# Ordering of the next image's group-mean matmul against the other users of its PSUM bank in the attention schedule

A Trainium2 kernel in raw Bass, reviewed for correctness before it was run.

## The reference

~~~python
import numpy as np
import jax
import jax.numpy as jnp
def _softmax(x, axis=-1):
    return jax.nn.softmax(x, axis=axis)
def _gelu(x):
    return jax.nn.gelu(x, approximate=True)
def _silu(x):
    return jax.nn.silu(x)
def _sigmoid(x):
    return jax.nn.sigmoid(x)
def _layernorm(x, axis=-1, eps=1e-5):
    m = jnp.mean(x, axis=axis, keepdims=True)
    v = jnp.var(x, axis=axis, keepdims=True)
    return (x - m) / jnp.sqrt(v + eps)
def _scatter_add(tgt, idx, src, axis=0):
    return tgt.at[idx].add(src)
def _segment_sum(src, seg, n):
    return jax.ops.segment_sum(src, seg, n)
kernel_name = 'mk_conv_seq_d2_conv_nchw128_4f1c5e'
def setup_inputs(seed: int = 0):
    np.random.seed(seed)
    _w = jnp.asarray
    def _rec_inputs():
        import jax
        import jax.numpy as jnp
        _gk = jax.random.key(seed)
        x = -0.0005207 + 1.001 * jax.random.normal(jax.random.fold_in(_gk, 1), (4, 128, 64, 64), jnp.float32)
        return x
    x = _rec_inputs()
    def _L0_conv_setup():
        import jax, jax.numpy as jnp
        import numpy as np
        NUM_GROUPS = 32
        EPS = 1e-05
        def group_norm(x, w, b):
            B, C, H, W = x.shape
            xg = x.reshape(B, NUM_GROUPS, -1)
            mean = jnp.mean(xg, axis=-1, keepdims=True)
            var = jnp.var(xg, axis=-1, keepdims=True)
            h = ((xg - mean) * jax.lax.rsqrt(var + EPS)).reshape(B, C, H, W)
            return h * w[None, :, None, None] + b[None, :, None, None]
        key = jax.random.key(seed)
        ks = jax.random.split(key, 3)
        B, C, H, W = (4, 128, 64, 64)
        x = jax.random.normal(ks[0], (B, C, H, W), dtype=jnp.float32)
        norm_w = jnp.ones((C,), jnp.float32)
        norm_b = jnp.zeros((C,), jnp.float32)
        qkv_w = jax.random.normal(ks[1], (3 * C, C), dtype=jnp.float32) * C ** (-0.5)
        qkv_b = jnp.zeros((3 * C,), jnp.float32)
        proj_w = jax.random.normal(ks[2], (C, C), dtype=jnp.float32) * C ** (-0.5)
        proj_b = jnp.zeros((C,), jnp.float32)
        return {'x': x, 'norm_w': norm_w, 'norm_b': norm_b, 'qkv_w': qkv_w, 'qkv_b': qkv_b, 'proj_w': proj_w, 'proj_b': proj_b}
    _L0_conv_all = _L0_conv_setup()
    _L0_conv_in = {k: v for k, v in _L0_conv_all.items() if k in ('norm_w', 'norm_b', 'qkv_w', 'qkv_b', 'proj_w', 'proj_b', )}
    del _L0_conv_all
    def _L1_conv_setup():
        import jax, jax.numpy as jnp
        import numpy as np
        def conv2d(x, w, stride=1, padding=1):
            return jax.lax.conv_general_dilated(x, w, (stride, stride), [(padding, padding)] * 2, dimension_numbers=('NCHW', 'OIHW', 'NCHW'))
        def batchnorm(x, g, b, eps=1e-05):
            m = x.mean(axis=(0, 2, 3), keepdims=True)
            v = x.var(axis=(0, 2, 3), keepdims=True)
            return g[None, :, None, None] * (x - m) * jax.lax.rsqrt(v + eps) + b[None, :, None, None]
        def deform_conv(x, offset, w):
            B, C, H, W = x.shape
            N = 9
            xp = jnp.pad(x, ((0, 0), (0, 0), (1, 1), (1, 1)))
            Hp, Wp = (H + 2, W + 2)
            dn = jnp.arange(-1, 2, dtype=x.dtype)
            pn_x = jnp.repeat(dn, 3)
            pn_y = jnp.tile(dn, 3)
            off = offset.transpose(0, 2, 3, 1)
            px = jnp.arange(1, H + 1, dtype=x.dtype)[None, :, None, None] + pn_x + off[..., :N]
            py = jnp.arange(1, W + 1, dtype=x.dtype)[None, None, :, None] + pn_y + off[..., N:]
            px = jnp.clip(px, 0, Hp - 1)
            py = jnp.clip(py, 0, Wp - 1)
            fx = jnp.floor(jax.lax.stop_gradient(px))
            fy = jnp.floor(jax.lax.stop_gradient(py))
            x0 = jnp.clip(fx, 0, Hp - 1)
            x1 = jnp.clip(fx + 1, 0, Hp - 1)
            y0 = jnp.clip(fy, 0, Wp - 1)
            y1 = jnp.clip(fy + 1, 0, Wp - 1)
            xf = xp.reshape(B, C, Hp * Wp)
            def gather(ix, iy):
                idx = (ix * Wp + iy).astype(jnp.int32).reshape(B, 1, -1)
                return jnp.take_along_axis(xf, idx, axis=2).reshape(B, C, H, W, N)
            g_lt = ((1 + (x0 - px)) * (1 + (y0 - py)))[:, None]
            g_rb = ((1 - (x1 - px)) * (1 - (y1 - py)))[:, None]
            g_lb = ((1 + (x0 - px)) * (1 - (y1 - py)))[:, None]
            g_rt = ((1 - (x1 - px)) * (1 + (y0 - py)))[:, None]
            xo = g_lt * gather(x0, y0) + g_rb * gather(x1, y1) + g_lb * gather(x0, y1) + g_rt * gather(x1, y0)
            xo = xo.reshape(B, C, H, W, 3, 3).transpose(0, 1, 2, 4, 3, 5).reshape(B, C, H * 3, W * 3)
            return jax.lax.conv_general_dilated(xo, w, (3, 3), 'VALID', dimension_numbers=('NCHW', 'OIHW', 'NCHW'))
        key = jax.random.key(seed)
        ks = jax.random.split(key, 4)
        B, Cin, P, H, W = (16, 128, 128, 56, 56)
        return {'x': jax.random.normal(ks[0], (B, Cin, H, W), jnp.float32), 'w1': jax.random.normal(ks[1], (P, Cin, 3, 3), jnp.float32) * 0.05, 'g1': jnp.ones((P,), jnp.float32), 'b1': jnp.zeros((P,), jnp.float32), 'w_off': jax.random.normal(ks[2], (18, P, 3, 3), jnp.float32) * 0.01, 'b_off': jnp.zeros((18,), jnp.float32), 'w2': jax.random.normal(ks[3], (P, P, 3, 3), jnp.float32) * 0.05, 'g2': jnp.ones((P,), jnp.float32), 'b2': jnp.zeros((P,), jnp.float32)}
    _L1_conv_all = _L1_conv_setup()
    _L1_conv_in = {k: v for k, v in _L1_conv_all.items() if k in ('w1', 'g1', 'b1', 'w_off', 'b_off', 'w2', 'g2', 'b2', )}
    del _L1_conv_all
    return {
        "x": x,
        "L0_conv_norm_w": _L0_conv_in["norm_w"],
        "L0_conv_norm_b": _L0_conv_in["norm_b"],
        "L0_conv_qkv_w": _L0_conv_in["qkv_w"],
        "L0_conv_qkv_b": _L0_conv_in["qkv_b"],
        "L0_conv_proj_w": _L0_conv_in["proj_w"],
        "L0_conv_proj_b": _L0_conv_in["proj_b"],
        "L1_conv_w1": _L1_conv_in["w1"],
        "L1_conv_g1": _L1_conv_in["g1"],
        "L1_conv_b1": _L1_conv_in["b1"],
        "L1_conv_w_off": _L1_conv_in["w_off"],
        "L1_conv_b_off": _L1_conv_in["b_off"],
        "L1_conv_w2": _L1_conv_in["w2"],
        "L1_conv_g2": _L1_conv_in["g2"],
        "L1_conv_b2": _L1_conv_in["b2"],
    }
def reference(x, L0_conv_norm_w, L0_conv_norm_b, L0_conv_qkv_w, L0_conv_qkv_b, L0_conv_proj_w, L0_conv_proj_b, L1_conv_w1, L1_conv_g1, L1_conv_b1, L1_conv_w_off, L1_conv_b_off, L1_conv_w2, L1_conv_g2, L1_conv_b2):
    import jax
    import jax.numpy as jnp
    def _L0_conv_ref(x, norm_w, norm_b, qkv_w, qkv_b, proj_w, proj_b):
        import jax, jax.numpy as jnp
        import numpy as np
        NUM_GROUPS = 32
        EPS = 1e-05
        def group_norm(x, w, b):
            B, C, H, W = x.shape
            xg = x.reshape(B, NUM_GROUPS, -1)
            mean = jnp.mean(xg, axis=-1, keepdims=True)
            var = jnp.var(xg, axis=-1, keepdims=True)
            h = ((xg - mean) * jax.lax.rsqrt(var + EPS)).reshape(B, C, H, W)
            return h * w[None, :, None, None] + b[None, :, None, None]
        B, C, H, W = x.shape
        N = H * W
        scale = C ** (-0.5)
        h = group_norm(x, norm_w, norm_b)
        qkv = jnp.einsum('bchw,dc->bdhw', h, qkv_w) + qkv_b[None, :, None, None]
        q, k, v = jnp.split(qkv.reshape(B, 3 * C, N), 3, axis=1)
        attn = jax.nn.softmax(jnp.einsum('bcn,bcm->bnm', q, k) * scale, axis=-1)
        out = jnp.einsum('bnm,bcm->bcn', attn, v).reshape(B, C, H, W)
        out = jnp.einsum('bchw,dc->bdhw', out, proj_w) + proj_b[None, :, None, None]
        return x + out
    def _L1_conv_ref(x, w1, g1, b1, w_off, b_off, w2, g2, b2):
        import jax, jax.numpy as jnp
        import numpy as np
        def conv2d(x, w, stride=1, padding=1):
            return jax.lax.conv_general_dilated(x, w, (stride, stride), [(padding, padding)] * 2, dimension_numbers=('NCHW', 'OIHW', 'NCHW'))
        def batchnorm(x, g, b, eps=1e-05):
            m = x.mean(axis=(0, 2, 3), keepdims=True)
            v = x.var(axis=(0, 2, 3), keepdims=True)
            return g[None, :, None, None] * (x - m) * jax.lax.rsqrt(v + eps) + b[None, :, None, None]
        def deform_conv(x, offset, w):
            B, C, H, W = x.shape
            N = 9
            xp = jnp.pad(x, ((0, 0), (0, 0), (1, 1), (1, 1)))
            Hp, Wp = (H + 2, W + 2)
            dn = jnp.arange(-1, 2, dtype=x.dtype)
            pn_x = jnp.repeat(dn, 3)
            pn_y = jnp.tile(dn, 3)
            off = offset.transpose(0, 2, 3, 1)
            px = jnp.arange(1, H + 1, dtype=x.dtype)[None, :, None, None] + pn_x + off[..., :N]
            py = jnp.arange(1, W + 1, dtype=x.dtype)[None, None, :, None] + pn_y + off[..., N:]
            px = jnp.clip(px, 0, Hp - 1)
            py = jnp.clip(py, 0, Wp - 1)
            fx = jnp.floor(jax.lax.stop_gradient(px))
            fy = jnp.floor(jax.lax.stop_gradient(py))
            x0 = jnp.clip(fx, 0, Hp - 1)
            x1 = jnp.clip(fx + 1, 0, Hp - 1)
            y0 = jnp.clip(fy, 0, Wp - 1)
            y1 = jnp.clip(fy + 1, 0, Wp - 1)
            xf = xp.reshape(B, C, Hp * Wp)
            def gather(ix, iy):
                idx = (ix * Wp + iy).astype(jnp.int32).reshape(B, 1, -1)
                return jnp.take_along_axis(xf, idx, axis=2).reshape(B, C, H, W, N)
            g_lt = ((1 + (x0 - px)) * (1 + (y0 - py)))[:, None]
            g_rb = ((1 - (x1 - px)) * (1 - (y1 - py)))[:, None]
            g_lb = ((1 + (x0 - px)) * (1 - (y1 - py)))[:, None]
            g_rt = ((1 - (x1 - px)) * (1 + (y0 - py)))[:, None]
            xo = g_lt * gather(x0, y0) + g_rb * gather(x1, y1) + g_lb * gather(x0, y1) + g_rt * gather(x1, y0)
            xo = xo.reshape(B, C, H, W, 3, 3).transpose(0, 1, 2, 4, 3, 5).reshape(B, C, H * 3, W * 3)
            return jax.lax.conv_general_dilated(xo, w, (3, 3), 'VALID', dimension_numbers=('NCHW', 'OIHW', 'NCHW'))
        out = jax.nn.relu(batchnorm(conv2d(x, w1), g1, b1))
        offsets = conv2d(out, w_off) + b_off[None, :, None, None]
        out = batchnorm(deform_conv(out, offsets, w2), g2, b2)
        return jax.nn.relu(out + x)
    def _gn(v, G=32, eps=1e-5):
        B_, C_, H_, W_ = v.shape
        g = v.reshape(B_, G, C_ // G, H_, W_)
        m = jnp.mean(g, axis=(2, 3, 4), keepdims=True)
        s = jnp.var(g, axis=(2, 3, 4), keepdims=True)
        return ((g - m) / jnp.sqrt(s + eps)).reshape(v.shape)
    def _ln_c(v, eps=1e-6):
        m = jnp.mean(v, axis=1, keepdims=True)
        s = jnp.var(v, axis=1, keepdims=True)
        return (v - m) / jnp.sqrt(s + eps)
    def _ln_t(v, eps=1e-5):
        m = jnp.mean(v, axis=-1, keepdims=True)
        s = jnp.var(v, axis=-1, keepdims=True)
        return (v - m) / jnp.sqrt(s + eps)
    def _to_tokens(v):
        B_, C_, H_, W_ = v.shape
        return v.reshape(B_, C_, H_ * W_).transpose(0, 2, 1)
    def _from_tokens(t, like):
        B_, C_, H_, W_ = like.shape
        return t.transpose(0, 2, 1).reshape(B_, C_, H_, W_)
    x = _L0_conv_ref(x, L0_conv_norm_w, L0_conv_norm_b, L0_conv_qkv_w, L0_conv_qkv_b, L0_conv_proj_w, L0_conv_proj_b)
    x = _L1_conv_ref(x, L1_conv_w1, L1_conv_g1, L1_conv_b1, L1_conv_w_off, L1_conv_b_off, L1_conv_w2, L1_conv_g2, L1_conv_b2)
    return x
_drawn_inputs = setup_inputs
def setup_inputs(seed=0):
    import zlib
    import numpy as np
    out = dict(_drawn_inputs(seed))
    spreads = {'L0_conv_norm_w': (1.0, 0.2),
     'L0_conv_norm_b': (0.0, 0.1),
     'L0_conv_qkv_b': (0.0, 0.1),
     'L0_conv_proj_b': (0.0, 0.1),
     'L1_conv_g1': (1.0, 0.2),
     'L1_conv_b1': (0.0, 0.1),
     'L1_conv_b_off': (0.0, 0.1),
     'L1_conv_g2': (1.0, 0.2),
     'L1_conv_b2': (0.0, 0.1)}
    factors = {}
    for name, (base, spread) in spreads.items():
        noise = np.random.default_rng([zlib.crc32(name.encode()), seed]).standard_normal(out[name].shape)
        drawn = base * np.exp(spread * noise) if base else spread * noise
        out[name] = jnp.asarray(drawn.astype(out[name].dtype))
    for name, factor in factors.items():
        out[name] = (out[name] * factor).astype(out[name].dtype)
    return out
~~~

## The kernel before

This version failed with a data race:

~~~text
PsumBankConflict: PSUM bank conflict (core 0): DVE READ(psum) and the earlier PE WRITE(psum) both use PSUM bank 4, partitions 0-31, and nothing orders them: the earlier instruction is PE instruction #659 and engine DVE is only synchronized with PE instructions through #658. Two engines may not access one 2048-byte PSUM bank within the same 32-partition quadrant at the same time, reads included and whether or not their bytes overlap (here partitions 0-127 on PE and 0-127 on DVE): the bank is one single-ported RAM per partition and the hardware does not arbitrate. On trn2 the NEFF runs to completion and NRT reports TRAINIUM_NC_ERROR_TYPE_PSUM_COLLISION (NRT_EXEC_COMPLETED_WITH_ERR, code 1004), a colliding read can return corrupted data and a colliding Activation or DVE write is mostly dropped; measured for every pairing of a PE write, an Activation read or write and a DVE read or write in one block, clean across quadrants and across banks. Order the two with a semaphore wait, or put them on different banks. (neuron-cc's scheduler fences such pairs, in a pass concourse does not run; Tile serializes the accesses to each PSUM bank.)
Prior Instruction I-13787 :  PE Matmult wait:S[gn_steps]>=R[PE_tmp_13784] out=[dt.float32@psum_set+2048:[[4096, 128], [1, 2]]] in=[dt.float32@small_set+4:[[64, 128], [1, 2]], dt.float32@constants_set+128:[[1470, 128], [1, 128]]] start_tensor_calc=True stop_tensor_calc=True tile_size=(128, 128) tile_position=(0, 0)  update:S[gn_product]++1
[cut]
~~~

Parts that the change does not touch are left out, as marked.

~~~python
import math
import concourse.bass as bass
from concourse import mybir
from contextlib import ExitStack
F32 = mybir.dt.float32
F16 = mybir.dt.float16
I32 = mybir.dt.int32
ALU = mybir.AluOpType
ACT = mybir.ActivationFunctionType
AX = mybir.AxisListType
B, C, HH, WW = 4, 128, 64, 64
N = HH * WW
NG_SIZE = C // 32
EPS = 1e-5
NCH = N // 512
QT = N // 128
CH = 1024
CPT = N // CH
CPI = QT * CPT
VW = 132
EARLY = 8
MEANS = 17
PSHIFT = 14.0 * math.log(2.0)
TAPS = 9
NOFF = 2 * TAPS
OPEN = 64
TW = 4
GROUPS = B * N // 128
GPI = N // 128
HALF = 16
NHALF = GROUPS // HALF
WR = TW + 2 + 2 * 2
WC = 12
KW = WR * WC
REACH = 2.0
SY = 2 * 6 + 1
SX = 2 * 5 + 1
PASSES = SY * SX
SLOTS = WW // TW + 2
PITCH = TW * SLOTS
GUARD = 64
IMG_ROWS = HH + 2
ROWS = 448
ZREP = ROWS * PITCH * 2 * C // (128 * 768)
NBUF = 4
SECT = ((0, 3), (3, 3), (6, 2))
W_QKV, W_PROJ = 0, 3 * C
W_1 = W_PROJ + C
W_2 = W_1 + TAPS * C
W_OFF = W_2 + TAPS * C
W_MM = W_OFF + TAPS * NOFF
V_NW, V_NB, V_BQ, V_BK, V_BV, V_BP, V_G1, V_B1, V_G2, V_B2 = range(W_MM, W_MM + 10)
W_BOFF = W_MM + 10
W_ALL = W_BOFF + NOFF
K_ID, K_GRP, K_JR = 0, 128, 256
K_JC = K_JR + TAPS * WR
K_LO = K_JC + TAPS * WC
K_SH = K_LO + GPI * NOFF
K_CA = K_SH + 2 * (PASSES + PASSES // 2)
K_CB = K_CA + 6
K_ALL = K_CB + 6
GN_STEPS = 9
L1_VAR1, L1_AB1, L1_MAX, L1_FLAG, L1_VAR2, L1_AB2 = 2, 5, 6, 9, 11, 14
FIN = 5
def build(nc, x, weights, consts, out):
    x1_dram = nc.dram_tensor("x1_scratch", [B, C, N], F32, kind="Internal").ap()
    xt_dram = nc.dram_tensor("xt_scratch", [ROWS * PITCH, 2 * C], F16, kind="Internal").ap()
# ... lines 68 to 70 left out
    with ctx:
        def sem(name):
            return ctx.enter_context(nc.semaphore(name))
        def sb_in(scope, name, shape, dt):
            return scope.enter_context(nc.sbuf_tensor(name, shape, dt))
        WF = sb_in(ctx, "weights_f32", [128, W_ALL], F32)
        WH = sb_in(ctx, "weights_hi", [128, W_MM], F16)
        WL = sb_in(ctx, "weights_lo", [128, W_MM], F16)
        CN = sb_in(ctx, "constants", [128, K_ALL], F32)
        OW1 = sb_in(ctx, "offset_w_hi_lo", [128, TAPS, 2 * NOFF], F16)
        OW2 = sb_in(ctx, "offset_w_hi_zero", [128, TAPS, 2 * NOFF], F16)
        SM = sb_in(ctx, "small", [128, 64], F32)
        ZT = sb_in(ctx, "zeros_f16", [128, 768], F16)
        CNT = sb_in(ctx, "pass_counts", [1, 6], I32)
        HIGH = sb_in(ctx, "offset_high", [128, GPI, NOFF], F32)
        ident = CN[:, K_ID:K_ID + 128]
        l0 = ExitStack()
        XIN = sb_in(l0, "x_image", [128, N], F32)
# ... lines 89 to 96 left out
        P = sb_in(l0, "probs", [128, CPT, CH], F32)
        PHh = sb_in(l0, "probs_hi", [128, CPT, 512], F16)
        PHl = sb_in(l0, "probs_lo", [128, CPT, 512], F16)
        PDTh = sb_in(l0, "probsT_dma_hi", [128, CPT, 4, 128], F16)
        PDTl = sb_in(l0, "probsT_dma_lo", [128, CPT, 4, 128], F16)
        PTh = sb_in(l0, "probsT_hi", [128, CPT, 4, 128], F16)
        PTl = sb_in(l0, "probsT_lo", [128, CPT, 4, 128], F16)
        ACC = sb_in(l0, "values_sum", [128, 2, VW], F32)
        ON = sb_in(l0, "attn_rows", [128, 2, 128], F32)
        RC = sb_in(l0, "sum_inverse", [128, 2, 1], F32)
        XR = sb_in(l0, "x_residual", [128, 2, 128], F32)
        XO = sb_in(l0, "x1_out", [128, 2, 128], F32)
        NM = sb_in(l0, "neg_max", [128, 2, CPT], F32)
        GATE = sb_in(l0, "pool_gate", [128, 1], F32)
        NB = sb_in(l0, "exp_bias", [128, 2, CPT], F32)
        NMF = sb_in(l0, "neg_max_row", [128, 2, 1], F32)
        AL = sb_in(l0, "chunk_factor", [128, 2, CPT], F32)
# ... lines 114 to 116 left out
        Y = sb_in(l1, "y1_then_z", [128, B, N], F32)
        OFF = sb_in(l1, "offsets", [128, B * 32, NOFF], F32)
        BS = sb_in(l1, "bn_stats", [128, B * NCH, 6], F32)
        XS = sb_in(l1, "xt_stage", [128, 2, 4, 2 * C], F16)
        l1a = ExitStack()
        XC = sb_in(l1a, "x1_rows", [128, 4, 512], F32)
        PDh = sb_in(l1a, "padded_hi", [128, HH + 2, WW + 2], F16)
        PDl = sb_in(l1a, "padded_lo", [128, HH + 2, WW + 2], F16)
        HT = sb_in(l1a, "h1_rows", [128, 4, 512], F32)
        OE = sb_in(l1a, "offset_rows", [128, 2, 512], F32)
        OR = sb_in(l1a, "offset_parts", [128, B * 32, 2 * NOFF], F32)
        l1a.close()
        l1b = ExitStack()
        XW = sb_in(l1b, "xt_windows", [128, NBUF, WW // TW, 2 * C], F16)
        HX = sb_in(l1b, "row_hats", [128, 2, HALF, TAPS, WR], F32)
        HY = sb_in(l1b, "col_hats", [128, 2, HALF, TAPS, WC], F32)
        SS = sb_in(l1b, "interp", [128, 2, TAPS, KW], F32)
# ... lines 134 to 139 left out
        FX = sb_in(l1c, "final", [128, 4 * B, N // 4], F32)
        l1c.close()
        l1.close()
        PS = ctx.enter_context(nc.psum_tensor("psum", [128, 8, 512], F32))
# ... lines 144 to 152 left out
        s_x = sem("image_loaded")
        s_tr = [sem(f"probs_dma_transposed{i}") for i in range(CPT)]
        s_xr = [sem(f"residual_loaded{i}") for i in range(2)]
        s_xo = [sem(f"x1_stored{i}") for i in range(2)]
# ... lines 157 to 161 left out
        names = dict(
            gn="gn_steps", gp="gn_product", rs="gn_rstd", h32="h_affine", hh="h_hi_ready", hl="h_lo_ready",
            qkv="qkv_product", evh="qkv_hi_ready", evl="qkv_lo_ready",
            S="scores", mx="chunk_max", nb="exp_bias_ready", exp="chunk_exp", nm="row_max", al="factor_ready", ph="probs_hi_ready", pl="probs_lo_ready",
            T="probs_transposed", hi="probsT_hi_ready", lo="probsT_lo_ready",
            av="values", oc="values_added", rc="sum_inverse_ready", on="attn_rows_ready", ft="attn_transposed", x1="x1_ready",
            chi="rows_hi_ready", clo="rows_lo_ready", cv="conv1", ye="y1_ready", bs="y1_stats",
            hA="h1_ready", hp="h1_split", of="offset_conv", oe="offset_rows_ready", ot="offset_transposed",
# ... lines 170 to 183 left out
        def _(sp):
# ... lines 185 to 188 left out
            for b in range(B):
                for t in range(QT):
                    T_ = b * QT + t
                    for j in range(CPT):
                        U = b * CPI + t * CPT + j
# ... lines 194 to 201 left out
                        if j == 0:
                            sp.wait_ge(s["x1"], T_ - 1 + OPEN)
                            sp.dma_start(XR[:, t % 2, :], x[b, :, 128 * t:128 * t + 128]).then_inc(s_xr[t % 2], 16)
                        if j == 3 and t >= 2:
                            sp.wait_ge(s["x1"], T_ - 1 + OPEN)
                            sp.dma_start(x1_dram[b, :, 128 * t - 256:128 * t - 128], XO[:, t % 2, :]).then_inc(s_xo[t % 2], 16)
                for t in (QT - 2, QT - 1):
                    sp.wait_ge(s["x1"], b * QT + t + 1 + OPEN)
                    sp.dma_start(x1_dram[b, :, 128 * t:128 * t + 128], XO[:, t % 2, :]).then_inc(s_xo[t % 2], 16)
            for par in range(2):
                sp.wait_ge(s_xo[par], B * QT // 2 * 16 + OPEN)
            sp.wait_ge(s_pz, 1)
            zeros = xt_dram.rearrange("(p a b) c -> p a (b c)", p=128, b=3)
# ... lines 215 to 257 left out
        def _(po):
# ... lines 259 to 271 left out
            def unit(b, t, par, j, scores, late2, late4, final):
                if scores:
                    U = b * CPI + t * CPT + j
                    after(po, "exp", U + 1)
                    po.wait_ge(s_tr[j], (b * QT + t) * 32 + OPEN)
                    po.tensor_tensor(GATE[:, 0:1], SM[:, 0:1], SM[:, 1:2], ALU.mult)
                    po.tensor_scalar(PHh[:, j, :], P[:, j, 0:512], 1.0, None, ALU.mult).then_inc(s["ph"], 1)
# ... lines 279 to 285 left out
            schedule(po, B - 1, unit, next_norm(False))
            after(po, "x1", B * QT)
            po.memset(OE[:, :, :], 0.0)
            for t in (PDh, PDl):
# ... lines 290 to 337 left out
        def _(act):
# ... lines 339 to 341 left out
            def unit(b, t, par, j, scores, late2, late4, final):
                U = b * CPI + t * CPT + j
                T_ = b * QT + t
# ... lines 345 to 370 left out
            def image(b, more):
                after(act, "av", b * CPI)
                for u in range(3 * NCH):
                    c, kind = divmod(u, 3)
# ... lines 375 to 384 left out
            image(B - 1, False)
            after(act, "x1", B * QT)
            act.wait_ge(s_pz, 7)
            def conv1_out(m, bank):
# ... lines 389 to 498 left out
        def _(ve):
# ... lines 500 to 524 left out
            def unit(b, t, par, j, scores, late2, late4, final):
                U = b * CPI + t * CPT + j
                T_ = b * QT + t
# ... lines 528 to 535 left out
                if late2:
                    after(ve, "hi", U - 1)
                    k = (j + 2) % 4
                    ve.tensor_tensor(PTl[:, k, :, :].rearrange("p m q -> p (m q)"), PS[:, 4 + j % 2, :],
                                     PTh[:, k, :, :].rearrange("p m q -> p (m q)"), ALU.subtract).then_inc(s["lo"], 1)
                if late4:
                    values_add(b, U - 4, T_ - 1, 1 - par, j)
# ... lines 543 to 558 left out
            def x1_out(T_, b, t, par):
# ... lines 560 to 563 left out
                ve.scalar_tensor_tensor(XO[:, par, :], PS[:, 4, 0:128], SM[:, 3:4], XR[:, par, :],
                                        ALU.add, ALU.add).then_inc(s["x1"], 1)
            def gn_stats(b, c):
                if c == 0:
# ... lines 568 to 612 left out
            def image(b, more):
                for u in range(3 * NCH):
# ... lines 615 to 620 left out
                    else:
                        hi, lo = ((Qh, Ql), (Kh, Kl))[kind]
                        bias = SM[:, 2:3] if kind == 0 else vec(V_BK)
                        ve.scalar_tensor_tensor(lo[:, sl], PS[:, u % 8, :], bias, hi[:, sl], ALU.add, ALU.subtract).then_inc(s["evl"], 1)
                schedule(ve, b, unit, next_norm(more, stats=lambda c: gn_stats(b + 1, c), channel=lambda: gn_channel(b + 1),
                                                group=lambda: gn_group(b + 1, 4), affine=lambda: gn_affine(b + 1),
                                                h32=lambda c: h_affine(b + 1, c), lo=lambda c: h_lo(b + 1, c)))
            with ve.Fori(0, B - 1) as b:
                image(b, True)
# ... lines 630 to 634 left out
                ve.bn_stats(bs, PS[:, bank, :]).then_inc(s["bs"], 1)
            def conv1_image(b, first):
                for rb in range(NCH):
                    after(ve, "chi", b * NCH + (rb + 1))
                    w = (slice(None), slice(1 + 8 * rb, 9 + 8 * rb), slice(1, WW + 1))
                    ve.tensor_tensor(PDl[w], XC[:, rb % 4, :].rearrange("p (r w) -> p r w", w=WW), PDh[w],
                                     ALU.subtract).then_inc(s["clo"], 1)
                    if rb >= 2 or not first:
                        conv1_stats(b * NCH + (rb - 2), (rb - 2) % 4)
            conv1_image(0, True)
            with ve.Fori(1, B) as b:
                conv1_image(b, False)
            for m in (B * NCH - 2, B * NCH - 1):
                conv1_stats(m, m % 4)
            lstep = [0]
            def l1(ins):
                lstep[0] += 1
                ins.then_inc(s["l1"], 1)
                after(ve, "l1", lstep[0])
            def norm(var_at, v0, gam, bet, sem_n):
                l1(ve.bn_aggr(SM[:, v0:v0 + 2], BS[:, :, :].rearrange("p a b -> p (a b)")))
                l1(ve.tensor_scalar(SM[:, v0 + 1:v0 + 2], SM[:, v0 + 1:v0 + 2], EPS, None, ALU.add))
                assert lstep[0] == var_at
                after(ve, "l1p", sem_n)
                l1(ve.tensor_tensor(SM[:, v0 + 3:v0 + 4], SM[:, v0 + 2:v0 + 3], gam, ALU.mult))
                l1(ve.tensor_tensor(SM[:, v0 + 4:v0 + 5], SM[:, v0:v0 + 1], SM[:, v0 + 3:v0 + 4], ALU.mult))
                l1(ve.tensor_tensor(SM[:, v0 + 5:v0 + 6], bet, SM[:, v0 + 4:v0 + 5], ALU.subtract))
            after(ve, "bs", B * NCH)
            norm(L1_VAR1, 10, vec(V_G1), vec(V_B1), 1)
            assert lstep[0] == L1_AB1
            def offset_finish(b):
                f0 = b * FIN
                od = OFF[:, bass.ds(b * GPI, GPI), :]
                oa = OR[:, bass.ds(b * GPI, GPI), 0:NOFF]
                ob = OR[:, bass.ds(b * GPI, GPI), NOFF:2 * NOFF]
                after(ve, "ocp", b * NCH + NCH)
                ve.tensor_tensor(od, oa, ob, ALU.add).then_inc(s["fin"], 1)
                after(ve, "fin", f0 + 1)
                ve.tensor_tensor(od, od, boff, ALU.add).then_inc(s["fin"], 1)
                after(ve, "fin", f0 + 2)
                ve.tensor_tensor(od, od, low, ALU.max).then_inc(s["fin"], 1)
                after(ve, "fin", f0 + 3)
                ve.tensor_tensor(od, od, HIGH[:, :, :], ALU.min).then_inc(s["fin"], 1)
                after(ve, "fin", f0 + 4)
                ve.tensor_reduce(SM[:, bass.ds(b + 48, 1)], od, AX.XY, ALU.max, apply_absolute_value=True).then_inc(s["fin"], 1)
            def h1_split(b, rbs, first):
                for rb in rbs:
                    n = b * NCH + rb
                    if rb < NCH:
                        after(ve, "hA", n + 1)
                        after(ve, "of", b * NCH + (min(rb + 2, NCH) - NCH))
                        w = (slice(None), slice(1 + 8 * rb, 9 + 8 * rb), slice(1, WW + 1))
                        ht = HT[:, rb % 4, :].rearrange("p (r w) -> p r w", w=WW)
                        ve.tensor_copy(PDh[w], ht).then_inc(s["dsh"], 1)
                        after(ve, "dsh", n + 1)
                        ve.tensor_tensor(PDl[w], ht, PDh[w], ALU.subtract).then_inc(s["hp"], 1)
                    if rb >= 2 or not first:
                        after(ve, "xth", n - 1)
                        src = PS[:, 4 + rb % 2, :].rearrange("p (t c) -> p t c", c=C)
                        xs = XS[:, rb % 2, :, :]
                        ve.tensor_tensor(xs[:, :, C:2 * C], src, xs[:, :, 0:C], ALU.subtract).then_inc(s["xe"], 1)
                    if rb == 5 and not first:
                        offset_finish(b - 1)
            h1_split(0, range(NCH), True)
            with ve.Fori(1, B) as b:
                h1_split(b, range(NCH), False)
            h1_split(B - 1, range(NCH, NCH + 2), False)
            offset_finish(B - 1)
            after(ve, "fin", B * FIN)
            l1(ve.tensor_reduce(SM[:, 28:29], SM[:, 48:48 + B], AX.X, ALU.max))
            assert lstep[0] == L1_MAX
            after(ve, "fl", 1)
            l1(ve.tensor_reduce(SM[0:1, 29:30], PS[0:1, 6, 0:128], AX.X, ALU.max))
            l1(ve.tensor_scalar(SM[0:1, 30:31], SM[0:1, 29:30], REACH, None, ALU.is_gt))
            l1(ve.scalar_tensor_tensor(CNT[0:1, :], CN[0:1, K_CA:K_CB], SM[0:1, 30:31], CN[0:1, K_CB:K_ALL], ALU.mult, ALU.add))
            assert lstep[0] == L1_FLAG
            after(ve, "fz", B)
            npass = ve.value_load(CNT[0:1, 0:1], min_val=1, max_val=PASSES)
            yflat = Y[:, :, :].rearrange("p b n -> p (b n)")
            def interp_lo(q, g, i):
                after(ve, "th", q * 3 + (i + 1))
                src = PS[0:KW, i, 0:384].rearrange("p (k t x) -> p k t x", k=3, t=8)
                hi = STh[0:KW, g % 2, :, 3 * i:3 * i + 3, :].rearrange("p t k x -> p k t x")
                lo = STl[0:KW, g % 2, :, 3 * i:3 * i + 3, :].rearrange("p t k x -> p k t x")
                ve.tensor_tensor(lo, src, hi, ALU.subtract).then_inc(s["tl"], 1)
            def sampled_lo(q, g, i):
                t0, nt = SECT[i]
                after(ve, "xh", q * 3 + (i + 1))
                src = PS[:, 3 + i, 0:144 * nt].rearrange("p (t k x) -> p t k x", t=nt, k=TAPS)
                hi = SOh[:, g % 2, :, 16 * t0:16 * (t0 + nt)].rearrange("p k (t x) -> p t k x", x=16)
                lo = SOl[:, g % 2, :, 16 * t0:16 * (t0 + nt)].rearrange("p k (t x) -> p t k x", x=16)
                ve.tensor_tensor(lo, src, hi, ALU.subtract).then_inc(s["xl"], 1)
            def z_add(q, h, g):
                after(ve, "c2", q + 1)
                band = yflat[:, bass.ds(h * (HALF * 128) + (g // 2) * 256, 256)].rearrange("p (r s t x) -> p s t r x", r=TW, s=2, t=8)
                yz = band[:, g % 2, :, :, :]
                src = PS[:, 6 + g % 2, 0:128].rearrange("p (t r x) -> p t r x", t=8, r=TW)
                ve.tensor_tensor(yz, src, yz, ALU.add).then_inc(s["z"], 1)
            with ve.Fori(0, npass) as n:
                def z_stats(h, c):
                    after(ve, "z", n * GROUPS + h * HALF + (4 * c + 4))
                    bs = BS[:, bass.ds(h * 4 + c, 1), :].rearrange("p a n -> p (a n)")
                    ve.bn_stats(bs, yflat[:, bass.ds(h * (HALF * 128) + c * 512, 512)]).then_inc(s["bs"], 1)
                def half_image(h, gs, first):
                    q0 = n * GROUPS + h * HALF
                    for g in gs:
                        if g < HALF:
                            for i in range(3):
                                interp_lo(q0 + g, g, i)
                        if 3 <= g < HALF + 3:
                            z_add(q0 + (g - 3), h, g - 3)
                        elif g < 3 and not first:
                            z_add(q0 + (g - 3), h - 1, g - 3 + HALF)
                        if g <= HALF and (g or not first):
                            for i in range(3):
                                sampled_lo(q0 + (g - 1), (g + 1) % 2, i)
                        if g >= 4 and g % 4 == 3:
                            z_stats(h, g // 4 - 1)
                        elif g == 3 and not first:
                            z_stats(h - 1, 3)
                half_image(0, range(HALF), True)
                with ve.Fori(1, NHALF) as h:
                    half_image(h, range(HALF), False)
                half_image(NHALF - 1, range(HALF, HALF + 4), False)
            after(ve, "bs", (npass + 1) * (B * NCH))
            ve.tensor_copy(SM[:, 41:42], BS[:, B * NCH - 1, 1:2])
            norm(L1_VAR2, 20, vec(V_G2), vec(V_B2), 2)
            assert lstep[0] == L1_AB2
            for i in range(4 * B):
                ve.wait_ge(s_fx[i // 4], 64)
                ve.scalar_tensor_tensor(FX[:, i, :], Y[:, i // 4, 1024 * (i % 4):1024 * (i % 4) + 1024], SM[:, 23:24],
                                        FX[:, i, :], ALU.mult, ALU.add).then_inc(s["fr"], 1)
        @block.tensor
        def _(pe):
            def three(dst, lh, ll, rh, rl, start, stop):
                pe.matmul(dst, lh, rh, start=start, stop=False)
                pe.matmul(dst, lh, rl, start=False, stop=False)
                return pe.matmul(dst, ll, rh, start=False, stop=stop)
            pe.wait_ge(s_open, 1)
            pe.wait_ge(s_w, 16)
            pe.wait_ge(s_k, 16)
            pe.matmul(PS[:, 7, 0:1], WF[:, W_PROJ:W_PROJ + C], vec(V_BV), start=True, stop=True).then_inc(s_bp, 1)
            pe.matmul(PS[:, 6, 0:C], WF[:, 2 * C:3 * C], WF[:, W_PROJ:W_PROJ + C], start=True, stop=True).then_inc(s_bp, 1)
            pe.wait_ge(s_ws, 1)
            def scores_of(U, t, j):
                after(pe, "exp", U - 1)
                qs = bass.ds(t * 128, 128)
                for e in range(2):
                    ks = slice(CH * j + 512 * e, CH * j + 512 * e + 512)
                    last = three(PS[:, 2 * (j % 2) + e, :], Qh[:, qs], Ql[:, qs], Kh[:, ks], Kl[:, ks], True, True)
                last.then_inc(s["S"], 1)
            def transposes(U, j, bank):
                after(pe, "exp", U + 1)
                after(pe, "lo", U - 1)
                for m in range(4):
                    last = pe.transpose(PS[:, bank, 128 * m:128 * m + 128], P[:, j, 512 + 128 * m:512 + 128 * m + 128], ident)
                last.then_inc(s["T"], 1)
            def values(U, T_, j):
                pe.wait_ge(s_tr[j], T_ * 32 + (32 + OPEN))
                after(pe, "oc", U - 1)
                for m in range(8):
                    if m == 4:
                        after(pe, "lo", U + 1)
                    th, tl = (PDTh, PDTl) if m < 4 else (PTh, PTl)
                    th, tl = th[:, j, m % 4, :], tl[:, j, m % 4, :]
                    v = 8 * j + m
                    dst = PS[:, 6 + j % 2, 0:129]
                    pe.matmul(dst, th, Vh[:, v, 0:129], start=m == 0, stop=False)
                    pe.matmul(dst[:, 0:128], th, Vl[:, v, :], start=False, stop=False)
                    last = pe.matmul(dst, tl, Vh[:, v, 0:129], start=False, stop=m == 7)
                last.then_inc(s["av"], 1)
            def unit(b, t, par, j, scores, late2, late4, final):
                U = b * CPI + t * CPT + j
                T_ = b * QT + t
                if scores:
                    scores_of(U, t, j)
                if late2:
                    if j == 2:
                        after(pe, "x1", T_ - 1)
                    transposes(U - 2, (j + 2) % 4, 4 + j % 2)
                if late4:
                    values(U - 4, T_ - 1, j)
                if final and j == 1:
                    after(pe, "on", T_ - 1)
                    after(pe, "lo", U - 2)
                    pe.transpose(PS[:, 4, 0:128], ON[:, par, :], ident).then_inc(s["ft"], 1)
            def group_means(b, bank):
                after(pe, "gn", b * GN_STEPS + 3)
                pe.matmul(PS[:, bank, 0:2], CN[:, K_GRP:K_GRP + 128], SM[:, 4:6], start=True, stop=True).then_inc(s["gp"], 1)
            def next_means(b):
                after(pe, "lo", (b - 1) * CPI + (MEANS - 2))
                group_means(b, 4)
                after(pe, "gn", b * GN_STEPS + 4)
            group_means(0, 0)
            def image(b, more):
                after(pe, "gn", b * GN_STEPS + 4)
                for u in range(3 * NCH):
                    c, kind = divmod(u, 3)
                    if u == 0:
                        after(pe, "exp", b * CPI)
                    if u == 4:
                        after(pe, "x1", b * QT)
                    if kind == 0:
                        after(pe, "hl", b * NCH + (c + 1))
                    if u >= 8:
                        after(pe, "evl", b * (3 * NCH) + (u - 7))
                    cs = slice(512 * c, 512 * c + 512)
                    if kind < 2:
                        w = slice(kind * C, kind * C + C)
                        last = three(PS[:, u % 8, :], WH[:, w], WL[:, w], HNh[:, cs], HNl[:, cs], True, True)
                    else:
                        w = slice(2 * C, 3 * C)
                        for i in range(4):
                            m = slice(512 * c + 128 * i, 512 * c + 128 * i + 128)
                            last = three(PS[:, u % 8, 128 * i:128 * i + 128], HNh[:, m], HNl[:, m], WH[:, w], WL[:, w], True, True)
                    last.then_inc(s["qkv"], 1)
                after(pe, "evl", (b + 1) * (3 * NCH))
                schedule(pe, b, unit, next_norm(more, means=lambda: next_means(b + 1)))
            with pe.Fori(0, B - 1) as b:
                image(b, True)
            image(B - 1, False)
            after(pe, "x1", B * QT)
            with pe.Fori(0, B) as b:
                for rb in range(NCH):
                    after(pe, "clo", b * NCH + min(rb + 2, NCH))
                    after(pe, "ye", b * NCH + (rb - 3))
                    after(pe, "bs", b * NCH + (rb - 3))
                    for k in range(TAPS):
                        dx, dy = divmod(k, 3)
                        w = slice(W_1 + k * C, W_1 + k * C + C)
                        win = (slice(None), slice(8 * rb + dx, 8 * rb + dx + 8), slice(dy, dy + WW))
                        last = three(PS[:, rb % 4, :].rearrange("p (r w) -> p r w", w=WW), WH[:, w], WL[:, w], PDh[win], PDl[win], k == 0, k == TAPS - 1)
                    last.then_inc(s["cv"], 1)
            after(pe, "ye", B * NCH)
            after(pe, "bs", B * NCH)
            def offset_image(b, rbs, first):
                for rb in rbs:
                    n = b * NCH + rb
                    if rb < NCH:
                        after(pe, "hA", n + 1)
                        after(pe, "xe", n - 1)
                        for t in range(4):
                            tt = slice(128 * t, 128 * t + 128)
                            last = pe.transpose(PS[:, 4 + rb % 2, tt], HT[:, rb % 4, tt], ident)
                        last.then_inc(s["xt"], 1)
                        after(pe, "hp", b * NCH + min(rb + 2, NCH))
                        after(pe, "oe", n - 1)
                        dst = PS[0:2 * NOFF, rb % 2, :].rearrange("p (r w) -> p r w", w=WW)
                        for k in range(TAPS):
                            dx, dy = divmod(k, 3)
                            win = (slice(None), slice(8 * rb + dx, 8 * rb + dx + 8), slice(dy, dy + WW))
                            pe.matmul(dst, OW1[:, k, :], PDh[win], start=k == 0, stop=False)
                            last = pe.matmul(dst, OW2[:, k, :], PDl[win], start=False, stop=k == TAPS - 1)
                        last.then_inc(s["of"], 1)
                    if rb >= 2 or not first:
                        after(pe, "oe", n - 1)
                        after(pe, "ocp", n - 3)
                        for t in range(4):
                            tt = slice(128 * t, 128 * t + 128)
                            last = pe.transpose(PS[:, 2 + rb % 2, tt], OE[:, rb % 2, tt], ident)
                        last.then_inc(s["ot"], 1)
            offset_image(0, range(NCH), True)
            with pe.Fori(1, B) as b:
                offset_image(b, range(NCH), False)
            offset_image(B - 1, range(NCH, NCH + 2), False)
            after(pe, "l1", L1_MAX)
            pe.transpose(PS[0:1, 6, 0:128], SM[:, 28:29], ident).then_inc(s["fl"], 1)
            after(pe, "l1", L1_FLAG)
            after(pe, "xe", B * NCH)
            npass = pe.value_load(CNT[0:1, 0:1], min_val=1, max_val=PASSES)
            def interp_transposes(q, g):
                after(pe, "pr", q + 1)
                for i in range(3):
                    after(pe, "tl", q * 3 + (i - 2))
                    for k in range(3):
                        last = pe.transpose(PS[0:KW, i, 128 * k:128 * k + 128], SS[:, g % 2, 3 * i + k, :], ident)
                    last.then_inc(s["tt"], 1)
            def sample(q, g, i):
                t0, nt = SECT[i]
                if i == 0:
                    after(pe, "tl", q * 3 + 3)
                after(pe, "xl", q * 3 + (i - 2))
                for t in range(t0, t0 + nt):
                    xw = XW[0:KW, (g // 2) % NBUF, 8 * (g % 2) + t, :]
                    sh = STh[0:KW, g % 2, t, :, :].rearrange("p k x -> p (k x)")
                    sl = STl[0:KW, g % 2, t, :, :].rearrange("p k x -> p (k x)")
                    last = three(PS[:, 3 + i, 144 * (t - t0):144 * (t - t0) + 144], xw[:, 0:C], xw[:, C:2 * C], sh, sl, True, True)
                last.then_inc(s["mm"], 1)
            def conv2(q, g, dx):
                if dx == 0:
                    after(pe, "xl", q * 3 + 3)
                    after(pe, "z", q - 1)
                for k in range(3 * dx, 3 * dx + 3):
                    w = slice(W_2 + k * C, W_2 + k * C + C)
                    last = three(PS[:, 6 + g % 2, 0:128], WH[:, w], WL[:, w], SOh[:, g % 2, k, :], SOl[:, g % 2, k, :], k == 0, k == TAPS - 1)
                if dx == 2:
                    last.then_inc(s["c2"], 1)
            with pe.Fori(0, npass) as n:
                def half_image(h, gs, first):
                    hid = n * NHALF + h
                    for g in gs:
                        q = hid * HALF + g
                        if g < HALF:
                            interp_transposes(q, g)
                        for i in range(3):
                            if g <= HALF and (g or not first):
                                p = (g - 1) % HALF
                                if i == 0 and p % 2 == 0:
                                    pe.wait_ge(s_ld[(p // 2) % NBUF], (hid * 2 + ((g - 1) // 8 + 1)) * 48)
                                sample(q - 1, p, i)
                            if g >= 2 or not first:
                                conv2(q - 2, g % 2, i)
                half_image(0, range(HALF), True)
                with pe.Fori(1, NHALF) as h:
                    half_image(h, range(HALF), False)
                half_image(NHALF - 1, range(HALF, HALF + 2), False)
def next_norm(more, **steps):
    def at(t, j):
        if not more:
            return
        k = t * CPT + j
        if 4 <= k < 4 + NCH and "stats" in steps:
            steps["stats"](k - 4)
        when = {MEANS - 1: "channel", MEANS: "means"}
        if when.get(k) in steps:
            steps[when[k]]()
        for name, at_step in (("group", MEANS), ("rstd", MEANS), ("affine", MEANS + 1)):
            if k == at_step and name in steps:
                steps[name]()
        for name, first in (("h32", MEANS + 2), ("hi", MEANS + 3), ("lo", MEANS + 3)):
            c = k - first
            if 0 <= c < NCH and name in steps:
                steps[name](c)
    return at
def schedule(eng, b, unit, extra):
    def tile(t, par, static):
        for j in range(CPT):
            n = None if static is None else static * CPT + j
            scores = n is None or n < CPI
            late2 = n is None or 0 <= n - 2 < CPI
            late4 = n is None or 0 <= n - 4 < CPI
            final = static is None or 2 <= static < QT + 2
            if scores or late2 or late4 or (final and j < 2):
                unit(b, t, par, j, scores, late2, late4, final)
            if static is not None:
                extra(static, j)
    for t in range(EARLY):
        tile(t, t % 2, t)
    with eng.Fori(EARLY // 2, QT // 2) as i:
        for par in range(2):
            tile(i * 2 + par, par, None)
    for t in (QT, QT + 1):
        tile(t, t % 2, t)
def kernel(**inputs):
    import numpy as np
    import concourse.bacc as bacc
    from concourse.bass_utils import run_bass_kernel_spmd as run
    a = {k: np.asarray(v) for k, v in inputs.items()}
    def taps(w):
        return w.reshape(w.shape[0], C, TAPS).transpose(1, 2, 0).reshape(C, -1)
    cols = [a["L0_conv_norm_w"], a["L0_conv_norm_b"], *a["L0_conv_qkv_b"].reshape(3, C), a["L0_conv_proj_b"],
            a["L1_conv_g1"], a["L1_conv_b1"], a["L1_conv_g2"], a["L1_conv_b2"]]
    weights = np.concatenate(
        [a["L0_conv_qkv_w"][0:2 * C].T, a["L0_conv_qkv_w"][2 * C:3 * C], a["L0_conv_proj_w"].T, taps(a["L1_conv_w1"]), taps(a["L1_conv_w2"]), taps(a["L1_conv_w_off"]),
         np.stack(cols, axis=1), np.broadcast_to(a["L1_conv_b_off"][None, :], (C, NOFF))], axis=1)
    p = np.arange(128)
    consts = np.zeros((128, K_ALL), np.float32)
    consts[:, K_ID:K_ID + 128] = np.eye(128)
    consts[:, K_GRP:K_GRP + 128] = (p[:, None] // NG_SIZE == p[None, :] // NG_SIZE) / NG_SIZE
    t, r, c = p // 16, p // TW % TW, p % TW
    dx, dy = np.arange(TAPS) // 3, np.arange(TAPS) % 3
    jr = np.arange(WR)[None, None, :] - r[:, None, None] - dx[None, :, None] - 2
    jc = np.arange(WC)[None, None, :] - c[:, None, None] - dy[None, :, None] - 3
    consts[:, K_JR:K_JC] = jr.reshape(128, -1)
    consts[:, K_JC:K_LO] = jc.reshape(128, -1)
    q = np.arange(GPI)[None, :, None]
    row = TW * (q // 2) + r[:, None, None] + dx[None, None, :] - 1
    col = 32 * (q % 2) + (TW * t + c)[:, None, None] + dy[None, None, :] - 1
    consts[:, K_LO:K_SH] = -1.0 - np.concatenate([row, col], axis=2).reshape(128, -1)
    shifts = [(WR * (i - SY // 2), WC * (j - SX // 2)) for i in range(SY) for j in range(SX)]
    consts[:, K_SH:K_SH + 2 * PASSES] = np.array(shifts).reshape(1, -1)
# ... lines 1016 to 1019 left out
    aps = {k: nc.dram_tensor(k, v.shape, F32, kind="ExternalInput").ap() for k, v in arrays.items()}
    out = nc.dram_tensor("out", (B, C, HH, WW), F32, kind="ExternalOutput").ap()
# ... lines 1022 to 1025 left out
~~~

## The change

While attention runs on one image, the kernel computes the next image's group-norm statistics. The cross-channel averaging is a small matmul into PSUM bank 4, which the attention pipeline also uses for probability transposes and for the transposed attention rows. The change makes the tensor engine wait until the vector engine has consumed the attention-row transpose of the current step. Only then does it write the group means, and it resumes the pipeline once those means have been read.

~~~diff
--- before.py
+++ after.py
@@ -821,9 +821,9 @@
             def group_means(b, bank):
                 after(pe, "gn", b * GN_STEPS + 3)
                 pe.matmul(PS[:, bank, 0:2], CN[:, K_GRP:K_GRP + 128], SM[:, 4:6], start=True, stop=True).then_inc(s["gp"], 1)
             def next_means(b):
-                after(pe, "lo", (b - 1) * CPI + (MEANS - 2))
+                after(pe, "x1", (b - 1) * QT + MEANS // CPT - 1)
                 group_means(b, 4)
                 after(pe, "gn", b * GN_STEPS + 4)
             group_means(0, 0)
             def image(b, more):
~~~

## The check

The check is the build for the chip, then a run in the instruction-level simulator with its race detector on. The run must end, and the outputs must be finite and agree with the reference within bounds. The ways it can end:

A. it passes
B. a data race: two accesses to the same memory (SBUF, PSUM or DRAM) that nothing orders, a PSUM bank conflict among them
C. a semaphore race: a wait that different increments can meet, or an increment or clear that is not ordered with a wait and can change what the wait sees
D. deadlock or hang: instructions wait on each other for ever, whether the build finds the cycle, the simulator stops, or the run times out
E. NaN or inf turns up in an output or on the way
F. wrong values: finite, but they differ from the reference by more than the check allows
G. a read of memory that was never written or still holds another tile's data, or an access out of bounds
H. the build refuses the kernel: no space, an operand or instruction that the hardware rules do not allow, or a check of the builder such as low-precision accumulation
I. the chip stops the program with an error

## The review, before the run

**Where the changed line runs.** `schedule` calls `unit` and then `extra`. `MEANS = 17` gives t=4, j=1, inside the static part because `EARLY` is 8. On PE, unit (4,1) issues scores 17, transposes 15 into bank 5, values 13 into bank 7, and `pe.transpose(PS[:, 4, 0:128], ON[...])` with `ft`. `next_means(b+1)` follows.

**The old fault.** Counting PE matmuls and transposes in image 0:
- 3 at setup and 144 for qkv.
- 18·6 for scores, 16·4 for transposes, 14·24 for values, and 3 row transposes.

The sum is 658, so #658 is the `ft` transpose and #659 is the group-mean matmul. The conflicting DVE read is therefore `x1_out` of tile 2. The old `lo` wait (15) was already implied by `after(pe, "lo", U - 2)` and did not order that read.

**The new count.** The argument is next image b, so `(b - 1) * QT + MEANS // CPT - 1` is 32·(current image)+3. Row transposes begin at t=2, so at t=4 the third `x1` increment belongs to tile 2. It sits on the very `scalar_tensor_tensor` that reads `PS[:, 4, 0:128]`. An off-by-one here would leave the race, but 3 is right. PE needs the same value one unit later through `after(pe, "x1", T_ - 1)` at j=2.

**Other users of bank 4.**
- Transposes 14 were written there. The row transpose waits for 15 `lo` increments, which covers index 14, and `lo` follows ACT's `hi`. Reaching `x1` implies all of this.
- After the matmul, PE waits for gn step 4 before unit (4,2) writes transposes 16 into bank 4. The same protocol served bank 0 for image 0, and no conflict was reported there.

The Trainium skill's PSUM page makes bank and quadrant the unit that must be ordered. Both sides are now ordered in that sense.

**Deadlock.** DVE runs `gn_group` at `extra(4,1)`, and that must wait for `gp`. If `x1_out` came after it, the new wait would close a cycle. The old message rules this out: DVE knew PE only through #658 at the read, whereas passing the `gp` wait would have given it #659. So `x1_out` precedes `gn_group` on DVE. It needs `ft`, already issued. The XR load for tile 2 was issued by SP at t=2, and the store of tile 0 at t=2, j=3. Neither depends on later PE work.

**Build and semaphores.** In the attention schedule `x1` has one incrementing engine and rises monotonically. The expression has the same form as the one it replaces. The last image passes `more=False`, so no call occurs.

**Later phases, read where visible.**
- The qkv bank reuse is guarded by `exp`, `x1` and `evl`.
- conv1 reuses `rb % 4` after `ye` and `bs` reach n−3.
- Offset banks are guarded by `xe`, `oe` and `ocp`.
- Sampling banks are guarded by `tl`, `xl` and `z`.

These counts each cover the previous occupant.

**Numerics, shapes, initialisation.** The change touches none of them. Removing the overwrite of tile 2's first two columns can only help.

**Least trust.** The old run stopped in image 0 at tile 4, so everything after that is unproven by the message shown. The weakest visible spot is Pool's `po.tensor_tensor(GATE[:, 0:1], SM[:, 0:1], SM[:, 1:2], ALU.mult)`, which runs on every scored unit. If the omitted `gn_affine` writes those two columns for the next image at (4,2), the read is unordered against it. The lines shown neither confirm nor exclude this. Steps up to gn step 3 of the next image had run without such a report.

Chances: A 70%, B 13%, C 2%, D 5%, E 1%, F 5%, G 1%, H 2%, I 1%.

Forecast: A

## The result

The version deadlocked.

~~~text
DeadlockException: Deadlock detected!
simulate(): machine quiescent with 8 timeline(s) still parked — deadlock:
  core 0 I-10810: parked on SemWait { wait: SyncWait { sync_type: semaphore, id: 157, ant_name: Some("attn_transposed"), wait_mode: sem_ge_reg, wait_value: None, wait_reg: Some("DVE_tmp_10770") }, receive_overhead_ns: 11 }
  core 0 I-14980: parked on DeviceAcquire { device: Engine { engine: PE, component: WAIT_STAGE }, role: OTHER, parts: DeviceParts { mask: 65535, mode: 0 } }
  core 0 I-14980: parked on SemWait { wait: SyncWait { sync_type: semaphore, id: 152, ant_name: Some("probsT_lo_ready"), wait_mode: sem_ge_reg, wait_value: None, wait_reg: Some("PE_tmp_14977") }, receive_overhead_ns: 29 }
  core 0 I-14981: parked on DeviceAcquire { device: Engine { engine: PE, component: WAIT_STAGE }, role: OTHER, parts: DeviceParts { mask: 65535, mode: 0 } }
  core 0 I-20656: parked on SemWait { wait: SyncWait { sync_type: semaphore, id: 145, ant_name: Some("chunk_exp"), wait_mode: sem_ge_reg, wait_value: None, wait_reg: Some("Pool_tmp_4711") }, receive_overhead_ns: 8 }
  core 0 I-6220: parked on SemWait { wait: SyncWait { sync_type: semaphore, id: 139, ant_name: Some("qkv_product"), wait_mode: sem_ge_reg, wait_value: None, wait_reg: Some("Activation_tmp_6217") }, receive_overhead_ns: 8 }
  core 0 I-6222: parked on DeviceAcquire { device: Engine { engine: Activation, component: WAIT_STAGE }, role: OTHER, parts: DeviceParts { mask: 65535, mode: 0 } }
  core 0 I-825: parked on SemWait { wait: SyncWait { sync_type: semaphore, id: 158, ant_name: Some("x1_ready"), wait_mode: sem_ge_imm, wait_value: Some(96), wait_reg: None }, receive_overhead_ns: 0 }
  Core 0: DVE waits for PE, PE waits for DVE.
  The program has branches, so an instruction said to be still to come may never run.
  Core 0: DVE is stuck at I-10810 (EventSemaphore, just before kernel.py:564): attn_transposed (Sem157) is 95 and must be >= 96. PE I-13420 (Matmult, kernel.py:820) adds 1 on each pass of its loop, and PE is stuck in that loop at I-14980; 19 more instructions would add to it.
  Core 0: PE is stuck at I-14980 (Matmult, kernel.py:820): probsT_lo_ready (Sem152) is 192 and must be >= 195. DVE I-10087 (TensorTensor, kernel.py:539) adds 1 on each pass of its loop, and DVE is stuck in that loop at I-10810; 79 more instructions would add to it.
[cut]
~~~

## The repair

A later version passed the same check. Against the failing version:

~~~diff
--- before.py
+++ after.py
@@ -810,19 +810,20 @@
                     scores_of(U, t, j)
                 if late2:
                     if j == 2:
                         after(pe, "x1", T_ - 1)
                     transposes(U - 2, (j + 2) % 4, 4 + j % 2)
                 if late4:
                     values(U - 4, T_ - 1, j)
                 if final and j == 1:
                     after(pe, "on", T_ - 1)
-                    after(pe, "lo", U - 2)
+                    if late4:
+                        after(pe, "lo", U - 2)
                     pe.transpose(PS[:, 4, 0:128], ON[:, par, :], ident).then_inc(s["ft"], 1)
             def group_means(b, bank):
                 after(pe, "gn", b * GN_STEPS + 3)
                 pe.matmul(PS[:, bank, 0:2], CN[:, K_GRP:K_GRP + 128], SM[:, 4:6], start=True, stop=True).then_inc(s["gp"], 1)
             def next_means(b):
                 after(pe, "x1", (b - 1) * QT + MEANS // CPT - 1)
                 group_means(b, 4)
                 after(pe, "gn", b * GN_STEPS + 4)
             group_means(0, 0)
~~~

## Why

**The lines at fault.** The version deadlocks in the PE `unit`, in two lines that the change did not touch:

`after(pe, "lo", U - 2)`
`pe.transpose(PS[:, 4, 0:128], ON[:, par, :], ident).then_inc(s["ft"], 1)`

They run whenever `final and j == 1`, including the last drain step of an image. `schedule` ends with `for t in (QT, QT + 1)`, so the last `t` is 33. At t=33, j=1, n = 33·4+1 = 133. `CPI` is 32·4 = 128, so n−2 = 131 and n−4 = 129 both fall outside the range, and `late2` and `late4` are false. `unit` is still called, because `final` holds and j < 2. The wait then asks for U−2 = b·128 + 131 `lo` increments.

**What DVE supplies.** In the lines shown, `lo` is incremented only under `if late2:`, that is 128 times per image. In image 0 the wait asks for 131 where 128 exist.

**The numbers in the message.** The visible SP waits on `x1` add `OPEN` (64) to their counts, and the printed values fit that offset.
- `probsT_lo_ready` is 192 = 128 + 64 and must reach 195 = 131 + 64.
- `attn_transposed` is 95 = 31 + 64 and must reach 96 = 32 + 64.
- SP is parked on `x1_ready` at 96. This is `b * QT + t + 1 + OPEN` for b=0, t=31.

So the stop is at the end of image 0, on tile 31, the image's last tile.

**The cycle, in code order.** On PE, the t=33 row transpose (line 820) comes after every scored unit of image 0 and before every unit of image 1. On DVE, `x1_out` of tile 31 (line 564) comes after all 128 `lo` subtractions (line 539) of image 0 and before those of image 1. DVE at `x1_out` waits for the 32nd `ft`, which is PE's parked transpose. That transpose waits for three more `lo` increments, which lie behind DVE's parked instruction. Those increments would also need probability transposes that PE has yet to issue. The parked waits on Activation (`qkv_product`), Pool (`chunk_exp`) and SP (`x1_ready`) are consistent with followers of this pair.

**Relation to the change.** The `lo` wait stood in the version before. That run stopped at the bank conflict on PE instruction #659, in the fifth tile step of image 0, and never reached the drain. The new wait in `next_means` let the run continue and plays no part in the cycle. The failing run passed that point in image 0 without the old report.

**The repair.** `if late4:` before the `lo` wait is the whole repair. For j=1, `late4` is true at t=2 to 7, in the `Fori` body and at t=32 (n−4 = 125). It is false only at t=33, so only the impossible wait goes.

This is a cure and not a silencing. The last probability transpose in bank 4 is index 126, written at n=128. PE's row transpose at t=32 waits for U−2 = 127 `lo` increments, which covers index 126. At t=33 no later probability transpose is left to protect against. The last user of bank 4 before that write is the t=32 row transpose, read by `x1_out`. The `lo` wait did not name that reader.

**What is not settled.** The body of `after` and the line that increments `on` are left out, so the order of the t=33 write behind that last read cannot be quoted. It presumably follows from `after(pe, "on", T_ - 1)`. The later version passed with the race detector on, which supports it.

## On a chip

It would hang on a chip as well: PE's wait needs increments that DVE can only make after PE has moved on. This rests on the code's counts and on the Trainium skill's page Debugging Trainium Hangs, which names an unsatisfiable set of semaphore waits as a cause of kernel hangs; a chip run is not run.

## The review in hindsight

The step that went wrong is the deadlock paragraph. It tested only what the new wait depends on at tile step 4 (`gn_group`, `ft`, the SP load and store), and did not count the untouched waits. The `lo` wait was checked at a single trip: "The row transpose waits for 15 `lo` increments, which covers index 14". That holds in the steady state but was never worked out for the drain.

The review saw the right region: "everything after that is unproven by the message shown". It then chose the Pool `GATE` read as the least trusted spot. This run went to the end of image 0 with no report there.

The printed code was enough to find the fault. `unit` is entered at t=33 because of `(final and j < 2)`, while `late2` is already false, so U−2 = 131 exceeds the 128 `lo` increments of the image. Its reading of the new `x1` count as 3 is consistent with the run, which went past the old conflict.

## What to carry to other kernels

When a fix removes the first failure of a run, the code beyond the old stopping point was not reached in that run, so its waits need counting even though the diff does not touch them. In a software pipeline, put each wait's target through the last drain step and compare it with the total number of increments under their own guard. A wait whose guard (`final`) outlives the producer's guard (`late2`) can ask for increments that the other engine reaches only later.
